# Two-layer decoder: attention, fp8 linear, gated scan, soft expert routing

A Trainium2 kernel in raw Bass, and a series of changes to it. Each change is traced through the code, then its result is given.

The kernel keeps the activations of 16 batches of 128 tokens in `m.x` and runs one stage after another on it: `load_block`, the narrow and wide attentions, `fp8_linear`, `gated_scan`, `route`, `experts` and `combine`. Each stage opens an `nc.Block()` with one instruction stream per engine and its own semaphores from `Sems`. Inside a stage the streams form a software pipeline over batches or experts, in most stages partly unrolled and partly in a register loop driven by `walk` or `run`, with two-slot buffers chosen by the parity `p` or `q`. The tensor engine fills PSUM, the scalar and vector engines copy it out, the Pool engine prepares masked operands, and counted waits order every hand-over and every reuse of a slot. In `experts`, the Gelu bias of each expert is first copied by the vector engine into the two-slot buffer `b1`.

## The inputs

The reference program's inputs, by name, type and shape:

~~~text
x: float32 [16, 128, 128]
ctx_1024: float32 [16, 77, 128]
mask_SxS2_bk1: bool [128, 77]
L0_attn_Wq: float32 [128, 128]
L0_attn_Wk: float32 [128, 128]
L0_attn_Wv: float32 [128, 128]
L0_attn_Wo: float32 [128, 128]
L0_xattn_W_q: float32 [128, 1024]
L0_xattn_W_k: float32 [128, 1024]
L0_xattn_W_v: float32 [128, 1024]
L0_xattn_W_o: float32 [1024, 128]
L0_ffn_weight: float32 [128, 128]
L0_ffn_bias: float32 [128]
L1_attn_Wg: float32 [128, 128]
L1_attn_bg: float32 [128]
L1_attn_Wv: float32 [128, 128]
L1_attn_bv: float32 [128]
L1_attn_Wd: float32 [128, 128]
L1_attn_bd: float32 [128]
L1_xattn_Wq: float32 [128, 128]
L1_xattn_bq: float32 [128]
L1_xattn_Wk: float32 [128, 128]
L1_xattn_bk: float32 [128]
L1_xattn_Wv: float32 [128, 128]
L1_xattn_bv: float32 [128]
L1_xattn_Wo: float32 [128, 128]
L1_xattn_bo: float32 [128]
L1_ffn_norm_gamma: float32 [128]
L1_ffn_slot_norm_gamma: float32 [128]
L1_ffn_slot_embeds: float32 [8, 64, 128]
L1_ffn_w1: float32 [8, 128, 512]
L1_ffn_b1: float32 [8, 512]
L1_ffn_w2: float32 [8, 512, 128]
L1_ffn_b2: float32 [8, 128]
~~~

## The kernel

This version passes the check below. Parts that the changes do not touch are left out, as marked.

~~~python
from contextlib import ExitStack
from types import SimpleNamespace
import numpy as np
import concourse.bass as bass
from concourse import mybir
F32, BF16, F16, I32, U8 = (mybir.dt.float32, mybir.dt.bfloat16, mybir.dt.float16, mybir.dt.int32, mybir.dt.uint8)
FP8 = mybir.dt.float8e4
ALU = mybir.AluOpType
ACT = mybir.ActivationFunctionType
AX = mybir.AxisListType
B, S, D = 16, 128, 128
H, DK = 16, 8
HD = 64
C2 = 77
NG, HG = 4, 4
NCH = H * HD // 128
E, SL, HID = 8, 64, 512
NHC = HID // 128
ES = E * SL
EPS = 1e-5
MASKED = -float(2.0 ** 100)
RSQRT_MAGIC = 1597463007.0
ROWS = ["L1_attn_bg", "L1_attn_bv", "L1_attn_bd", "L1_xattn_bq", "L1_ffn_norm_gamma", "L1_ffn_slot_norm_gamma"]
BG, BV, BD, BQ, GAMMA, SGAMMA, B1 = range(7)
def wait(eng, sem, value):
    if isinstance(value, int) and value <= 0:
        return
    eng.wait_ge(sem, value)
def valid(b):
    return not isinstance(b, int) or 0 <= b < B
def walk(eng, n, lo, hi, body):
# ... lines 32 to 34 left out
    with eng.Fori(lo // 2, hi // 2) as r:
        body(2 * r, 0)
        body(2 * r + 1, 1)
    for t in range(hi, n):
        body(t, t % 2)
def Sems(nc, ctx, prefix, names):
    return SimpleNamespace(**{n: ctx.enter_context(nc.semaphore(f"{prefix}_{n}")) for n in names.split()})
def rsqrt(dve, link, y, v, t):
    link(dve.tensor_scalar(y.bitcast(I32), v.bitcast(I32), 1, None, ALU.logical_shift_right))
    link(dve.tensor_scalar(y.bitcast(I32), y.bitcast(I32), -1.0, RSQRT_MAGIC, ALU.mult, ALU.add))
    for _ in range(4):
        link(dve.tensor_tensor(t, y, y, ALU.mult))
        link(dve.tensor_tensor(t, t, v, ALU.mult))
# ... lines 48 to 64 left out
def normalise(dve, m, out, b, **how):
    return dve.tensor_scalar(out, m.x[:, b, :], m.mv[:, b, 0:1], m.rstd[:, bass.ds(b, 1)], ALU.subtract, ALU.mult, **how)
def load_block(nc, ctx, m, d):
    s = Sems(nc, ctx, "ld", "x0 x1 x2 x3 ctx ident small self_w cross_w keys_w prep stats ctx_t ctx_tc vec_t vec_c wt wt_c "
             "kT kTc sn sn_t sn_c bf rot slots mask")
    s_x = (s.x0, s.x1, s.x2, s.x3)
    KB = 4
    kraw = B // KB * (NCH + 1)
    with ExitStack() as tmp, nc.Block() as block:
        sb = lambda n, sh, dt: tmp.enter_context(nc.sbuf_tensor(n, sh, dt))
        ps = [tmp.enter_context(nc.psum_tensor(f"ld_ps{i}", [128, 512], F32)) for i in range(4)]
        ctx_raw = sb("ctx_raw", [C2, B, D], F32)
        vec_rows = sb("vec_rows", [len(ROWS) + E * NHC, 128], F32)
        w_raw = sb("ffn_w_raw", [128, 128], F32)
        w_clip = sb("ffn_w_clip", [128, 2, 128], F32)
        w8 = sb("ffn_w8", [128, 2, 128], FP8)
        w_val = sb("ffn_w_val", [128, 2, 128], F32)
        w_big = sb("ffn_w_big", [128, 128], F32)
        wk_wide = sb("wk_wide", [128, H * HD], F32)
# ... lines 84 to 92 left out
        def _(sp):
            for g in range(4):
                sp.dma_start(m.x[:, 4 * g:4 * g + 4, :], d.x[4 * g:4 * g + 4].rearrange("b t f -> t b f")).then_inc(s_x[g], 16)
            sp.dma_start(ctx_raw[:, :, :], d.ctx_1024.rearrange("b k f -> k b f")).then_inc(s.ctx, 16)
            sp.dma_start(wk_wide[:, :], d.L0_xattn_W_k).then_inc(s.keys_w, 16)
            sp.dma_start(wk_narrow[:, :], d.L1_xattn_Wk).then_inc(s.keys_w, 16)
            sp.dma_start(bk_row[:, :], d.L1_xattn_bk.rearrange("(a n) -> a n", a=1)).then_inc(s.keys_w, 16)
            sp.dma_start(slots[:, :, :], d.L1_ffn_slot_embeds.rearrange("(c e) s f -> (e s) c f", c=4)).then_inc(s.slots, 16)
            sp.dma_start(m.wq_wide[:, :], d.L0_xattn_W_q).then_inc(m.s_weights, 16)
            sp.dma_start(m.wv_wide[:, :], d.L0_xattn_W_v).then_inc(m.s_weights, 16)
            sp.dma_start(m.wo_wide[:, :, :], d.L0_xattn_W_o.rearrange("(c p) f -> p c f", p=128)).then_inc(m.s_weights, 16)
            for dst, src in ((m.wg, d.L1_attn_Wg), (m.wvs, d.L1_attn_Wv), (m.wd, d.L1_attn_Wd), (m.wq1, d.L1_xattn_Wq),
                             (m.wv1, d.L1_xattn_Wv), (m.wo1, d.L1_xattn_Wo)):
                sp.dma_start(dst[:, :], src).then_inc(m.s_weights, 16)
        @block.scalar
        def _(act):
# ... lines 109 to 112 left out
            act.dma_start(m.wv0[:, :], d.L0_attn_Wv).then_inc(m.s_weights, 16)
            act.dma_start(m.wo0[:, :], d.L0_attn_Wo).then_inc(m.s_weights, 16)
            act.dma_start(m.headmask[:, :, :], d.headmask).then_inc(m.s_weights, 16)
            act.dma_start(w_raw[:, :], d.L0_ffn_weight).then_inc(s.small, 16)
            act.dma_start(m.ffn_bias[:, :], d.L0_ffn_bias.partition_broadcast(128)).then_inc(m.s_weights, 16)
            act.dma_start(mask8[:, :], d.mask_SxS2_bk1).then_inc(s.mask, 16)
            for i, n in enumerate(ROWS):
                act.dma_start(vec_rows[i:i + 1, :], d.rows[n].rearrange("(a n) -> a n", a=1)).then_inc(s.cross_w, 16)
            act.dma_start(vec_rows[len(ROWS):, :], d.L1_ffn_b1.rearrange("e (c p) -> (e c) p", p=128)).then_inc(s.cross_w, 16)
            act.dma_start(m.bv1[:, :], d.L1_xattn_bv.rearrange("(a n) -> a n", a=1)).then_inc(m.s_weights, 16)
            act.dma_start(m.bo1[:, :], d.L1_xattn_bo.rearrange("(a n) -> a n", a=1)).then_inc(m.s_weights, 16)
            for g in range(4):
                act.wait_ge(s.ctx_t, g + 1)
                act.activation(m.ctxT[:, 4 * g:4 * g + 4, :], ps[g % 2][:, 0:4 * C2].rearrange("p (b k) -> p b k", b=4),
                               ACT.Copy).then_inc(s.ctx_tc, 1)
            act.wait_ge(s.vec_t, 1)
            act.activation(m.vec[:, :], ps[2][:, 0:len(ROWS) + E * NHC], ACT.Copy).then_inc(s.vec_c, 1)
            for i in range(kraw):
                g, c = divmod(i, NCH + 1)
                act.wait_ge(s.kT, i + 1)
                src = ps[i % 2][:, 0:KB * C2].rearrange("p (b k) -> p b k", b=KB)
                dst = m.kT_wide[:, KB * g:KB * g + KB, c, :] if c < NCH else m.kT1[:, KB * g:KB * g + KB, :]
                act.activation(dst, src, ACT.Copy).then_inc(s.kTc, 1)
            act.wait_ge(s.wt, 1)
            act.activation(m.ffn_wT[:, :], ps[2][:, 0:128], ACT.Copy).then_inc(s.wt_c, 1)
            act.wait_ge(s.sn_t, 1)
            act.wait_ge(s.prep, 7)
            act.activation(m.snT[:, :], ps[3][:, :], ACT.Copy, scale=m.gg[:, 0:1]).then_inc(s.sn_c, 1)
        @block.tensor
        def _(pe):
            pe.wait_ge(s.ident, 16)
            pe.wait_ge(s.ctx, 16)
            for g in range(4):
                wait(pe, s.ctx_tc, g - 1)
                for i in range(4):
                    ins = pe.transpose(ps[g % 2][:, i * C2:(i + 1) * C2], ctx_raw[:, 4 * g + i, :], m.ident[0:C2, 0:C2])
                ins.then_inc(s.ctx_t, 1)
            pe.wait_ge(s.cross_w, 16 * (len(ROWS) + 1))
            n = len(ROWS) + E * NHC
            pe.transpose(ps[2][:, 0:n], vec_rows[:, :], m.ident[0:n, 0:n]).then_inc(s.vec_t, 1)
            pe.wait_ge(s.keys_w, 48)
            pe.wait_ge(s.ctx_tc, 4)
            pe.wait_ge(s.prep, 1)
            for i in range(kraw):
                g, c = divmod(i, NCH + 1)
# ... lines 158 to 163 left out
                ins.then_inc(s.kT, 1)
            pe.wait_ge(s.vec_c, 1)
            pe.wait_ge(s.prep, 5)
            pe.transpose(ps[2][:, 0:128], w_val[:, 0, :], m.ident[:, :]).then_inc(s.wt, 1)
            pe.wait_ge(s.prep, 6)
            for c in range(4):
                ins = pe.transpose(ps[3][:, c * 128:(c + 1) * 128], slots2[:, c, :], m.ident[:, :])
            ins.then_inc(s.sn_t, 1)
        @block.gpsimd
        def _(pool):
            pool.memset(m.causal[:, :, :], 0.0).then_inc(s.mask, 1)
            pool.wait_ge(s.mask, 17)
            pool.affine_select(out=m.causal[:, :, :], in_=m.causal[:, :, :], compare_op=ALU.is_ge, fill=MASKED, base=0,
                               pattern=[[0, HG], [-1, 128]], channel_multiplier=1).then_inc(m.s_causal, 1)
        @block.vector
        def _(dve):
# ... lines 180 to 184 left out
            for i in range(2):
                w = m.wqk[:, i, :].rearrange("p (n two) -> p n two", two=2)
                r = m.wqk[:, 2 + i, :].rearrange("p (n two) -> p n two", two=2)
                dve.tensor_scalar(r[:, :, 0], w[:, :, 1], -1.0, None, ALU.mult).then_inc(s.rot, 1)
                dve.tensor_copy(r[:, :, 1], w[:, :, 0]).then_inc(s.rot, 1)
            for b in range(B):
# ... lines 191 to 209 left out
            dve.tensor_tensor(slots2[:, :, :], slots[:, :, :], rs[:, :].unsqueeze(2).broadcast_to([128, 4, 128]),
                              ALU.mult).then_inc(s.prep, 1)
            dve.wait_ge(s.vec_c, 1)
            dve.tensor_tensor(m.gg[:, :], m.vec[:, GAMMA:GAMMA + 1], m.vec[:, SGAMMA:SGAMMA + 1], ALU.mult).then_inc(s.prep, 1)
            dve.tensor_scalar(m.half_b[:, 0:1], m.vec[:, BG:BG + 1], 0.5, None, ALU.mult).then_inc(s.bf, 1)
            dve.tensor_scalar(m.half_b[:, 1:2], m.vec[:, BD:BD + 1], 0.5, None, ALU.mult).then_inc(s.bf, 1)
            dve.tensor_scalar(m.half_b[:, 2:3], m.vec[:, BQ:BQ + 1], float(DK) ** -0.5, None, ALU.mult).then_inc(s.bf, 1)
            dve.wait_ge(s.mask, 17)
            for i in range(HG):
                dve.tensor_scalar(m.xmask[:, i, :], mask8[:, :], MASKED, None, ALU.mult).then_inc(s.bf, 1)
            dve.wait_ge(s.stats, B)
            dve.wait_ge(s.bf, 4 + HG)
            dve.wait_ge(s.rot, 4)
def narrow_attention(nc, ctx, m, name, K, cross):
    s = Sems(nc, ctx, name, "xn xt xtc proj rope1 q km vp v sc mx sub ex pt ptc pv rec nrm ot otc y res stats ctxc")
    wv, wo = (m.wv1, m.wo1) if cross else (m.wv0, m.wo0)
    with ExitStack() as tmp, nc.Block() as block:
        sb = lambda n, sh, dt=F32: tmp.enter_context(nc.sbuf_tensor(f"{name}_{n}", sh, dt))
        pb = lambda n, sh, dt=F32: tmp.enter_context(nc.psum_tensor(f"{name}_{n}", sh, dt))
# ... lines 229 to 242 left out
        O = pO[:, 0:H * (DK + 1)].rearrange("p (h w) -> p h w", h=H)
        SC = lambda g: pS[g % 2][:, :, :].rearrange("p a b -> p (a b)")[:, 0:HG * K].rearrange("p (a b) -> p a b", a=HG)
        N = B + 3
        LO, HI = 6, 16
# ... lines 247 to 360 left out
        def _(pool):
            def body(t, p):
                if not valid(t):
                    return
                if cross:
                    wait(pool, s.vp, t - 1)
                    pool.tensor_copy(cur[:, p, :], m.ctxT[:, t, :]).then_inc(s.ctxc, 1)
                    k = m.kT1[:, t, :]
                else:
                    wait(pool, s.q, t + 1)
                    k = qk[:, p, 1, :]
                wait(pool, s.sc, 4 * (t - 1))
                pool.tensor_tensor(kmask[:, p, :, :], k.unsqueeze(1).broadcast_to([128, HG, K]), m.headmask[:, :, 0:K],
                                   ALU.mult).then_inc(s.km, 1)
            walk(pool, B, LO, HI, body)
        @block.scalar
        def _(act):
            act.wait_ge(m.s_ones, m.ones_base + 2)
            def body(t, p):
                for g in range(NG):
# ... lines 381 to 383 left out
                    if valid(bt):
                        v = 4 * bt + gt
                        wait(act, s.pt, v + 1)
                        wait(act, s.pv, v - 1)
                        act.activation(probT[:, g % 2, :, :], pT[g % 2][0:K, :, :], ACT.Copy).then_inc(s.ptc, 1)
                    if valid(b):
                        wait(act, s.sub, u + 1)
                        act.activation(prob[:, g % 2, :, :], prob[:, g % 2, :, :], ACT.Exp).then_inc(s.ex, 1)
                    if g == 0 and valid(t):
                        wait(act, s.xt, t + 1)
                        wait(act, s.vp, t - 1)
                        wait(act, s.proj, t - 1)
                        act.activation(xnT[:, p, :], pVX[:, 0, :], ACT.Copy).then_inc(s.xtc, 1)
                    if g == 1 and valid(t - 3):
                        wait(act, s.ot, t - 2)
                        wait(act, s.y, t - 3)
                        act.activation(attT[:, :], pY[:, 0, :], ACT.Copy).then_inc(s.otc, 1)
                    if g == 2 and valid(t):
                        wait(act, s.vp, t + 1)
                        wait(act, s.pv, 4 * (t - 1))
                        act.activation(vx[:, p, :, 0:DK], pVX[0:K, 1, :].rearrange("p (h w) -> p h w", h=H),
                                       ACT.Copy).then_inc(s.v, 1)
                        if cross:
                            wait(act, s.proj, t + 1)
# ... lines 408 to 412 left out
def wide_attention(nc, ctx, m):
    name, K = "wide", C2
    s = Sems(nc, ctx, name, "xn xt xtc qv qve km ctxc sc mx sub ex pt ptc pv rec nrm ot otc y res stats zero")
    with ExitStack() as tmp, nc.Block() as block:
        sb = lambda n, sh, dt=F32: tmp.enter_context(nc.sbuf_tensor(f"{name}_{n}", sh, dt))
        pb = lambda n, sh, dt=F32: tmp.enter_context(nc.psum_tensor(f"{name}_{n}", sh, dt))
# ... lines 419 to 430 left out
        O = pO[:, 0:HG * (HD + 1)].rearrange("p (h w) -> p h w", h=HG)
        Y = pY[:, 0:128]
        SC = lambda g: pS[g % 2][:, 0:HG * K].rearrange("p (a b) -> p a b", a=HG)
        N = B + 4
        LO, HI = 6, 16
        def group(t, g, lag):
            back = (g - lag) // NG
            return t - 1 + back, (g - lag) % NG
        @block.tensor
        def _(pe):
            pe.wait_ge(s.zero, 2)
            def body(t, p):
                for g in range(NG):
                    b, q = t - 1, (p + 1) % 2
                    u = 4 * b + g
                    if valid(b):
                        if g == 0:
                            wait(pe, s.km, 2 * b + 2)
                            wait(pe, s.qve, 4 * b + 2)
                        wait(pe, s.sub, u - 1)
                        for i in range(2):
                            c = 2 * g + i
                            pe.matmul(pS[g % 2][:, 2 * K * i:2 * K * (i + 1)], qT[:, q, c, :], kblk[:, q, c, :, :],
                                      start=i == 0, stop=False, skip_group_check=True)
                        pe.matmul(SC(g), m.ident16[:, :], m.xmask[:, :, :], start=False, stop=True,
                                  skip_group_check=True).then_inc(s.sc, 1)
                    if g == 0 and valid(t):
                        wait(pe, s.xn, t + 1)
# ... lines 459 to 471 left out
                    if valid(bp):
                        v = 4 * bp + gp
                        wait(pe, s.ptc, v + 1)
                        if gp == 0:
                            wait(pe, s.qve, 4 * bp + 4)
                        wait(pe, s.nrm, v)
                        qp = q if g == 3 else p
                        for i in range(HG):
                            ins = pe.matmul(O[:, i, :], probT[:, gp % 2, i, :], vx[:, qp, HG * gp + i, :], start=True, stop=True)
                        ins.then_inc(s.pv, 1)
                    bo, go = group(t, g, 4)
                    if valid(bo):
# ... lines 484 to 497 left out
                        if gy == 0:
                            wait(pe, s.res, by)
                        for i in range(2):
                            ins = pe.matmul(Y, attT[:, gy % 2, i, :], m.wo_wide[:, 2 * gy + i, :],
                                            start=gy == 0 and i == 0, stop=gy == 3 and i == 1)
                        ins.then_inc(s.y, 1)
                    if g == 0:
                        bv, k, pv = t - 1, 3, (p + 1) % 2
                    else:
                        bv, k, pv = t, g - 1, p
                    if valid(bv):
                        if k == 0:
                            wait(pe, s.xtc, t + 1)
                        if k == 2:
                            wait(pe, s.ctxc, t + 1)
                        wait(pe, s.qve, 4 * bv + k)
                        if k >= 2:
                            half = 512 * (k - 2)
                            ins = pe.matmul(pQV[0:K, :], cur[:, pv, :], m.wv_wide[:, half:half + 512], start=True, stop=True)
                        else:
                            for i in range(4):
                                c = 4 * k + i
                                ins = pe.matmul(pQV[:, 128 * i:128 * i + 128], m.wq_wide[:, 128 * c:128 * c + 128],
                                                xnT[:, p, :], start=True, stop=True)
                        ins.then_inc(s.qv, 1)
            walk(pe, N, LO, HI, body)
        @block.vector
        def _(dve):
            for q in range(2):
                dve.memset(kblk[:, q, :, :, :], 0.0).then_inc(s.zero, 1)
                dve.memset(vx[:, q, :, HD:HD + 1], 1.0).then_inc(s.rec, 1)
            row_scale(dve, m)
            dve.wait_ge(s.rec, 2)
            def body(t, p):
# ... lines 532 to 534 left out
                for g in range(NG):
# ... lines 536 to 538 left out
                        wait(dve, s.sc, u + 1)
                        dve.tensor_reduce(mx[:, g % 2, :], SC(g), AX.X, ALU.max).then_inc(s.mx, 1)
                        wait(dve, s.mx, u + 1)
                        wait(dve, s.pt, u - 1)
                        dve.tensor_tensor(prob[:, g % 2, :, :], SC(g), mx[:, g % 2, :].unsqueeze(2).broadcast_to([128, HG, K]),
                                          ALU.subtract).then_inc(s.sub, 1)
                    bv, k, pv = (t - 1, 3, (p + 1) % 2) if g == 0 else (t, 2, p)
                    if g in (0, 3) and valid(bv):
                        wait(dve, s.qv, 4 * bv + k + 1)
                        if g == 3:
                            wait(dve, s.pv, 4 * (t - 1))
                        dve.tensor_copy(vx[:, pv, 8 * (k - 2):8 * (k - 2) + 8, 0:HD],
                                        pQV[0:K, :].rearrange("p (h w) -> p h w", h=8)).then_inc(s.qve, 1)
                    bp, gp = group(t, g, 3)
                    if valid(bp):
                        v = 4 * bp + gp
                        wait(dve, s.pv, v + 1)
                        dve.reciprocal(rec[:, gp % 2, :], O[:, :, HD]).then_inc(s.rec, 1)
                        wait(dve, s.rec, v + 3)
                        wait(dve, s.ot, v - 1)
                        dve.tensor_tensor(att[:, gp % 2, :, :], O[:, :, 0:HD],
                                          rec[:, gp % 2, :].unsqueeze(2).broadcast_to([128, HG, HD]), ALU.mult).then_inc(s.nrm, 1)
                    if g == 1 and valid(t - 3):
                        b3 = t - 3
# ... lines 563 to 569 left out
        def _(pool):
            pool.wait_ge(s.zero, 2)
            def body(t, p):
                if not valid(t):
                    return
                wait(pool, s.qv, 4 * (t - 1))
                wait(pool, s.km, 2 * t)
                pool.tensor_copy(cur[:, p, :], m.ctxT[:, t, :]).then_inc(s.ctxc, 1)
                wait(pool, s.sc, 4 * (t - 1))
                wait(pool, s.ctxc, t + 1)
                for i in range(2):
                    rows = slice(64 * i, 64 * i + 64)
                    wait(pool, s.km, 2 * t + i)
                    pool.tensor_copy(kblk[rows, p, :, i, :], m.kT_wide[rows, t, :, :]).then_inc(s.km, 1)
            walk(pool, B, LO, HI, body)
        @block.scalar
        def _(act):
            def body(t, p):
                for g in range(NG):
                    b = t - 1
                    u = 4 * b + g
                    if g == 0 and valid(t):
                        wait(act, s.xt, t + 1)
                        wait(act, s.qv, 4 * (t - 2) + 2)
                        act.activation(xnT[:, p, :], pR[:, 0, :], ACT.Copy).then_inc(s.xtc, 1)
                    bt, gt = group(t, g, 2)
                    if valid(bt):
                        v = 4 * bt + gt
                        wait(act, s.pt, v + 1)
                        wait(act, s.pv, v - 1)
                        act.activation(probT[:, g % 2, :, :], pT[g % 2][0:K, :, :], ACT.Copy).then_inc(s.ptc, 1)
                    if valid(b):
                        wait(act, s.sub, u + 1)
                        act.activation(prob[:, g % 2, :, :], prob[:, g % 2, :, :], ACT.Exp).then_inc(s.ex, 1)
                    bo, go = group(t, g, 4)
                    if valid(bo):
                        v = 4 * bo + go
                        wait(act, s.ot, v + 1)
                        wait(act, s.y, v - 1)
                        act.activation(attT[:, go % 2, :, :], pR[:, 1:3, :], ACT.Copy).then_inc(s.otc, 1)
                    if g in (1, 2) and valid(t):
                        wait(act, s.qv, 4 * t + g)
                        wait(act, s.sc, 4 * (t - 1))
                        act.activation(qT[:, p, 4 * (g - 1):4 * g, :], pQV[:, :].rearrange("p (c n) -> p c n", c=4),
                                       ACT.Copy, scale=float(HD) ** -0.5).then_inc(s.qve, 1)
            walk(act, N, LO, HI, body)
def fp8_linear(nc, ctx, m):
    s = Sems(nc, ctx, "lin", "x8 xb xt xtc y yc yb res stats")
    G = 4
    NS = B // G
    with ExitStack() as tmp, nc.Block() as block:
        sb = lambda n, sh, dt=F32: tmp.enter_context(nc.sbuf_tensor(f"lin_{n}", sh, dt))
        x8, xb, xbT = sb("x8", [128, 2, G, 128], FP8), sb("xb", [128, 2, G, 128], BF16), sb("xbT", [128, 2, G, 128], BF16)
        y16, yb = sb("y16", [128, 2, G, 128], F16), sb("yb", [128, 2, G, 128])
        pX = [tmp.enter_context(nc.psum_tensor(f"lin_pX{i}", [128, 2 * G, 128], BF16)) for i in range(2)]
        pY = [tmp.enter_context(nc.psum_tensor(f"lin_pY{i}", [128, G, 128], F32)) for i in range(2)]
        @block.tensor
        def _(pe):
            for t in range(NS + 1):
                if t < NS:
                    wait(pe, s.xb, t + 1)
                    wait(pe, s.xtc, t - 1)
                    for i in range(G):
                        ins = pe.transpose(pX[t % 2][:, i, :], xb[:, t % 2, i, :], m.ident16[:, :])
                    ins.then_inc(s.xt, 1)
                if t >= 1:
                    q = (t - 1) % 2
                    wait(pe, s.xtc, t)
                    wait(pe, s.yc, t - 2)
                    for i in range(G):
                        ins = pe.matmul(pY[q][:, i, :], xbT[:, q, i, :], m.ffn_wT[:, :], start=True, stop=True)
                    ins.then_inc(s.y, 1)
        @block.scalar
        def _(act):
            for t in range(NS + 1):
                if t < NS:
                    wait(act, s.xt, t + 1)
                    wait(act, s.y, t - 1)
                    act.activation(xbT[:, t % 2, :, :], pX[t % 2][:, 0:G, :], ACT.Copy).then_inc(s.xtc, 1)
                if t >= 1:
                    q = (t - 1) % 2
                    wait(act, s.y, t)
                    wait(act, s.yb, t - 2)
                    act.activation(y16[:, q, :, :], pY[q][:, :, :], ACT.Copy).then_inc(s.yc, 1)
        @block.gpsimd
        def _(pool):
            for t in range(NS):
                q = t % 2
                wait(pool, s.yc, t + 1)
                wait(pool, s.res, t - 1)
                pool.tensor_tensor(yb[:, q, :, :], y16[:, q, :, :], m.ffn_bias[:, :].unsqueeze(1).broadcast_to([128, G, 128]),
                                   ALU.add).then_inc(s.yb, 1)
        @block.vector
        def _(dve):
            row_scale(dve, m)
            for t in range(NS + 2):
                if t < NS:
                    for i in range(G):
                        ins = normalise(dve, m, x8[:, t % 2, i, :], G * t + i, saturate=False)
                    ins.then_inc(s.x8, 1)
                    wait(dve, s.x8, t + 1)
                    wait(dve, s.xt, t - 1)
                    dve.tensor_copy(xb[:, t % 2, :, :], x8[:, t % 2, :, :]).then_inc(s.xb, 1)
                if t >= 2:
                    k, rows = t - 2, slice(G * (t - 2), G * (t - 1))
                    wait(dve, s.yb, k + 1)
                    dve.tensor_tensor(m.x[:, rows, :], m.x[:, rows, :], yb[:, k % 2, :, :], ALU.add).then_inc(s.res, 1)
                    wait(dve, s.res, k + 1)
                    for i in range(G):
                        row_stats(dve, m, s.stats, G * k + i)
            dve.wait_ge(s.stats, B)
def gated_scan(nc, ctx, m):
    s = Sems(nc, ctx, "scan", "xn xt xtc pr th in2 h ht res stats")
    with ExitStack() as tmp, nc.Block() as block:
        sb = lambda n, sh, dt=F32: tmp.enter_context(nc.sbuf_tensor(f"scan_{n}", sh, dt))
        pb = lambda n, sh, dt=F32: tmp.enter_context(nc.psum_tensor(f"scan_{n}", sh, dt))
# ... lines 686 to 690 left out
        N, LO, HI = B + 3, 6, 16
        @block.tensor
        def _(pe):
            def body(t, p):
                if valid(t):
                    wait(pe, s.xn, t + 1)
                    wait(pe, s.xtc, t - 1)
                    pe.transpose(pX[p][:, 0:128], xn[:, p, :], m.ident[:, :]).then_inc(s.xt, 1)
                b, q = t - 1, (p + 1) % 2
                if valid(b):
                    wait(pe, s.xtc, b + 1)
                    wait(pe, s.th, b - 1)
                    for i, w in enumerate((m.wg, m.wvs, m.wd)):
                        ins = pe.matmul(pG[q][:, i, :], w[:, :], xnT[:, q, :], start=True, stop=True)
                    ins.then_inc(s.pr, 1)
                b = t - 3
                if valid(b):
                    wait(pe, s.h, b + 1)
                    wait(pe, s.res, b - 1)
                    pe.transpose(pH[q][:, 0:128], h[:, q, :], m.ident[:, :]).then_inc(s.ht, 1)
            walk(pe, N, LO, HI, body)
        @block.scalar
        def _(act):
            def body(t, p):
                if valid(t):
                    wait(act, s.xt, t + 1)
                    wait(act, s.pr, t - 1)
                    act.activation(xnT[:, p, :], pX[p][:, 0:128], ACT.Copy).then_inc(s.xtc, 1)
                b, q = t - 1, (p + 1) % 2
                if valid(b):
                    wait(act, s.pr, b + 1)
                    wait(act, s.in2, 2 * (b - 1))
                    act.activation(th[:, q, 0, :], pG[q][:, 0, :], ACT.Tanh, bias=m.half_b[:, 0:1], scale=0.5)
                    act.activation(th[:, q, 1, :], pG[q][:, 1, :], ACT.Tanh, bias=m.vec[:, BV:BV + 1])
                    act.activation(th[:, q, 2, :], pG[q][:, 2, :], ACT.Tanh, bias=m.half_b[:, 1:2], scale=0.5).then_inc(s.th, 1)
            walk(act, N, LO, HI, body)
# ... lines 727 to 729 left out
            def body(t, p):
                if valid(t):
                    wait(dve, s.xt, t - 1)
                    normalise(dve, m, xn[:, p, :], t).then_inc(s.xn, 1)
                b, q = t - 2, p
                if valid(b):
                    wait(dve, s.th, b + 1)
                    wait(dve, s.h, b - 1)
                    dve.scalar_tensor_tensor(out=inp[:, q, :], in0=th[:, q, 0, :], scalar=1.0, in1=th[:, q, 1, :],
                                             op0=ALU.add, op1=ALU.mult).then_inc(s.in2, 1)
                    dve.tensor_scalar(a[:, q, :], th[:, q, 2, :], 0.499, 0.5, ALU.mult, ALU.add).then_inc(s.in2, 1)
                    wait(dve, s.in2, 2 * b + 2)
                    wait(dve, s.ht, b - 1)
                    dve.tensor_tensor_scan(h[:, q, :], a[:, q, :], inp[:, q, :], 0.0, ALU.mult, ALU.add).then_inc(s.h, 1)
                b, q = t - 3, (p + 1) % 2
                if valid(b):
                    wait(dve, s.ht, b + 1)
                    dve.scalar_tensor_tensor(out=m.x[:, b, :], in0=pH[q][:, 0:128], scalar=0.5, in1=m.x[:, b, :],
                                             op0=ALU.mult, op1=ALU.add).then_inc(s.res, 1)
                    wait(dve, s.res, b + 1)
                    row_stats(dve, m, s.stats, b)
            walk(dve, N, LO, HI, body)
            dve.wait_ge(s.stats, B)
def route(nc, ctx, m):
    s = Sems(nc, ctx, "rt", "xn xt xtc lg lt mc md sub exc exd sd rd dn dt dtc sl slc rs")
    with ExitStack() as tmp, nc.Block() as block:
        sb = lambda n, sh, dt=F32: tmp.enter_context(nc.sbuf_tensor(f"rt_{n}", sh, dt))
        pb = lambda n: tmp.enter_context(nc.psum_tensor(f"rt_{n}", [128, 4, 128], F32))
# ... lines 758 to 764 left out
        N, LO, HI = B + 3, 6, 16
        @block.tensor
        def _(pe):
            def body(t, p):
# ... lines 769 to 789 left out
                if valid(b):
                    wait(pe, s.dtc, b + 1)
                    wait(pe, s.slc, b)
                    wait(pe, s.rs, b + 1)
                    pe.matmul(flat(pSl), m.xkeep[:, q, :], disp[:, q, :], start=True, stop=True).then_inc(s.sl, 1)
            walk(pe, N, LO, HI, body)
        @block.vector
        def _(dve):
# ... lines 798 to 805 left out
            def body(t, p):
# ... lines 807 to 810 left out
                if valid(b):
# ... lines 812 to 814 left out
                    wait(dve, s.exc, b - 1)
                    dve.tensor_reduce(mc[:, q:q + 1], flat(pL[q]), AX.X, ALU.max, negate=True).then_inc(s.mc, 1)
                    wait(dve, s.md, b + 1)
                    wait(dve, s.dt, b - 1)
# ... lines 819 to 830 left out
                if valid(b):
                    wait(dve, s.sl, b + 1)
                    dve.tensor_scalar(m.slotsT[:, :, b, :], flat(pSl).rearrange("p (e s) -> p e s", e=E),
                                      m.vec[:, GAMMA:GAMMA + 1], None, ALU.mult).then_inc(s.slc, 1)
            walk(dve, N, LO, HI, body)
            dve.wait_ge(s.slc, B)
        @block.scalar
        def _(act):
            def body(t, p):
                if valid(t):
                    wait(act, s.xt, t + 1)
                    wait(act, s.lg, t - 1)
                    act.activation(xnT[:, p, :], pX[:, 0, :], ACT.Copy).then_inc(s.xtc, 1)
                b, q = t - 2, p
                if valid(b):
                    wait(act, s.dt, b + 1)
                    wait(act, s.sl, b - 1)
                    act.activation(disp[:, q, :], flat(pD), ACT.Copy).then_inc(s.dtc, 1)
                b, q = t - 1, (p + 1) % 2
                if valid(b):
                    wait(act, s.mc, b + 1)
                    wait(act, s.sub, b + 1)
                    act.activation(dispT[:, q, :, :], dispT[:, q, :, :], ACT.Exp).then_inc(s.exd, 1)
                    act.activation(m.comb[:, :, b, :], flat(pL[q]).rearrange("p (e s) -> p e s", e=E), ACT.Exp, bias=mc[:, q:q + 1],
                                   accum_out=m.comb_sum[:, bass.ds(b, 1)]).then_inc(s.exc, 1)
            walk(act, N, LO, HI, body)
def experts(nc, ctx, m, d):
    s = Sems(nc, ctx, "ex", "h hc eo eoc b1 w1a w1b w2a w2b b2")
    NS = B * SL
    NQ = B // 2
    with ExitStack() as tmp, nc.Block() as block:
        sb = lambda n, sh, dt=F32: tmp.enter_context(nc.sbuf_tensor(f"ex_{n}", sh, dt))
        w1, w2 = sb("w1", [128, 2, HID]), sb("w2", [128, 2, NHC, 128])
        b2 = sb("b2", [128, E, 128])
        b1 = sb("b1", [128, 2, NHC])
        hT = sb("hT", [128, 2, NHC, NS])
        pH = [tmp.enter_context(nc.psum_tensor(f"ex_pH{i}", [128, 512], F32)) for i in range(4)]
        pE = [tmp.enter_context(nc.psum_tensor(f"ex_pE{i}", [128, 4, 128], F32)) for i in range(2)]
        w1s, w2s = (s.w1a, s.w1b), (s.w2a, s.w2b)
        def run(eng, body):
            body(0, 0)
            body(1, 1)
            with eng.Fori(1, E // 2) as r:
                body(2 * r, 0)
                body(2 * r + 1, 1)
            body(E, 0)
        inside = lambda e: not isinstance(e, int) or 0 <= e < E
        @block.sync
        def _(sp):
            sp.dma_start(b2[:, :, :], d.L1_ffn_b2.partition_broadcast(128)).then_inc(s.b2, 16)
            def body(e, q):
                if inside(e):
                    wait(sp, s.h, 8 * (e - 1))
                    sp.dma_start(w1[:, q, :], d.L1_ffn_w1[e]).then_inc(w1s[q], 16)
                    wait(sp, s.eo, 2 * (e - 1))
                    sp.dma_start(w2[:, q, :, :], d.L1_ffn_w2[e].rearrange("(c p) f -> p c f", p=128)).then_inc(w2s[q], 16)
            run(sp, body)
        @block.tensor
        def _(pe):
            def body(e, q):
                if inside(e):
                    wait(pe, w1s[q], 8 * (e - q) + 16)
                    for c in range(NHC):
                        for k in range(2):
                            n = 2 * c + k
                            wait(pe, s.hc, 8 * e + n - 3)
                            pe.matmul(pH[n % 4][:, :], w1[:, q, 128 * c:128 * c + 128],
                                      m.slotsT[:, e, 8 * k:8 * k + 8, :], start=True, stop=True).then_inc(s.h, 1)
                e1, q1 = e - 1, (q + 1) % 2
                if inside(e1):
                    wait(pe, w2s[q1], 8 * (e1 - q1) + 16)
                    wait(pe, s.hc, 8 * e1 + 8)
                    for r in range(2):
                        wait(pe, s.eoc, 2 * e1 + r - 1)
                        for j in range(4):
                            k = 4 * r + j
                            for c in range(NHC):
                                ins = pe.matmul(pE[r][:, j, :], hT[:, q1, c, 128 * k:128 * k + 128], w2[:, q1, c, :],
                                                start=c == 0, stop=c == NHC - 1)
                        ins.then_inc(s.eo, 1)
            run(pe, body)
        @block.scalar
        def _(act):
            def body(e, q):
                if inside(e):
                    wait(act, s.eo, 2 * (e - 1))
                    wait(act, s.b1, e + 1)
                    for c in range(NHC):
                        for k in range(2):
                            n = 2 * c + k
                            wait(act, s.h, 8 * e + n + 1)
                            act.activation(hT[:, q, c, 512 * k:512 * k + 512], pH[n % 4][:, :], ACT.Gelu,
                                           bias=b1[:, q, c:c + 1]).then_inc(s.hc, 1)
            run(act, body)
        @block.vector
        def _(dve):
            dve.wait_ge(s.b2, 16)
            def body(e, q):
                if inside(e):
                    wait(dve, s.hc, 8 * (e - 1))
                    dve.tensor_copy(b1[:, q, :], m.b1[:, e, :]).then_inc(s.b1, 1)
                e1 = e - 1
                if inside(e1):
                    for r in range(2):
                        wait(dve, s.eo, 2 * e1 + r + 1)
                        dve.tensor_tensor(m.eo[:, e1, 4 * r:4 * r + 4, :], pE[r][:, :, :],
                                          b2[:, e1, :].unsqueeze(1).broadcast_to([128, 4, 128]), ALU.add).then_inc(s.eoc, 1)
            run(dve, body)
            dve.wait_ge(s.eoc, 2 * E)
def combine(nc, ctx, m, out):
    s = Sems(nc, ctx, "cb", "rc ct ctc y res out")
    NQ = B // 2
    with ExitStack() as tmp, nc.Block() as block:
        sb = lambda n, sh, dt=F32: tmp.enter_context(nc.sbuf_tensor(f"cb_{n}", sh, dt))
        pb = lambda n: tmp.enter_context(nc.psum_tensor(f"cb_{n}", [128, 4, 128], F32))
# ... lines 946 to 950 left out
        def _(pe):
            for k in range(NQ + 1):
                if k < NQ:
                    for r in range(2):
                        n = 2 * k + r
                        wait(pe, s.ctc, n - 3)
                        for j in range(4):
                            e = 4 * r + j
                            ins = pe.transpose(pC[n % 4][:, j, :], m.comb[:, e, 2 * k:2 * k + 2, :], m.ident[:, :])
                        ins.then_inc(s.ct, 1)
                if k >= 1:
                    kk = k - 1
                    wait(pe, s.ctc, 2 * kk + 2)
                    for i in range(2):
                        b = 2 * kk + i
                        wait(pe, s.res, b - 3)
                        rows = slice(SL * i, SL * i + SL)
                        for e in range(E):
                            ins = pe.matmul(pY[b % 4][:, 0, :], combT[rows, kk % 2, e, :], m.eo[rows, e, kk, :],
                                            start=e == 0, stop=e == E - 1)
                        ins.then_inc(s.y, 1)
        @block.scalar
        def _(act):
            for n in range(2 * NQ):
                k, r = divmod(n, 2)
                act.wait_ge(s.ct, n + 1)
                wait(act, s.y, 2 * (k - 1))
                act.activation(combT[:, k % 2, 4 * r:4 * r + 4, :], pC[n % 4][:, :, :], ACT.Copy).then_inc(s.ctc, 1)
        @block.vector
        def _(dve):
            dve.reciprocal(rc[:, :], m.comb_sum[:, :]).then_inc(s.rc, 1)
            dve.wait_ge(s.rc, 1)
            for b in range(B):
                dve.wait_ge(s.y, b + 1)
                dve.scalar_tensor_tensor(out=res[:, b, :], in0=pY[b % 4][:, 0, :], scalar=rc[:, b:b + 1], in1=m.x[:, b, :],
                                         op0=ALU.mult, op1=ALU.add).then_inc(s.res, 1)
        @block.sync
        def _(sp):
            for k in range(4):
                sp.wait_ge(s.res, 4 * k + 4)
                sp.dma_start(out[4 * k:4 * k + 4].rearrange("b t f -> t b f"), res[:, 4 * k:4 * k + 4, :]).then_inc(s.out, 16)
            sp.wait_ge(s.out, 64)
def decoder_program(nc, d, out):
    d.rows = {"L1_attn_bg": d.L1_attn_bg, "L1_attn_bv": d.L1_attn_bv, "L1_attn_bd": d.L1_attn_bd, "L1_xattn_bq": d.L1_xattn_bq,
              "L1_ffn_norm_gamma": d.L1_ffn_norm_gamma, "L1_ffn_slot_norm_gamma": d.L1_ffn_slot_norm_gamma}
    ctx = ExitStack()
    with ctx:
        m = SimpleNamespace()
        sb = lambda n, sh, dt=F32: ctx.enter_context(nc.sbuf_tensor(n, sh, dt))
        sem = lambda n: ctx.enter_context(nc.semaphore(n))
        m.x = sb("x", [128, B, 128])
        m.mv, m.bn = sb("mv", [128, B, 2]), sb("bn", [128, B, 6])
        m.rstd, m.veps, m.tmp16 = sb("rstd", [128, B]), sb("veps", [128, B]), sb("tmp16", [128, B])
        m.ident, m.ident16, m.ones = sb("ident_s", [128, 128]), sb("ident16", [128, 128], BF16), sb("ones", [128, 4 * C2])
        m.vec = sb("vec", [128, len(ROWS) + E * NHC])
        m.b1 = m.vec[:, B1:].rearrange("p (e c) -> p e c", c=NHC)
        m.half_b, m.gg = sb("half_b", [128, 3]), sb("gg", [128, 1])
        m.snT = sb("snT", [128, ES])
        m.ffn_wT, m.ffn_bias = sb("ffn_wT", [128, 128], BF16), sb("ffn_bias", [128, 128])
        m.wg, m.wvs, m.wd = sb("wg", [128, 128]), sb("wvs", [128, 128]), sb("wd", [128, 128])
        m.wq1, m.wv1, m.wo1 = sb("wq1", [128, 128]), sb("wv1", [128, 128]), sb("wo1", [128, 128])
# ... lines 1012 to 1016 left out
        with ExitStack() as attn:
            sa = lambda n, sh, dt=F32: attn.enter_context(nc.sbuf_tensor(n, sh, dt))
# ... lines 1019 to 1021 left out
            with ExitStack() as first:
                sf = lambda n, sh, dt=F32: first.enter_context(nc.sbuf_tensor(n, sh, dt))
# ... lines 1024 to 1041 left out
def shape_constants():
# ... lines 1043 to 1048 left out
    for i, table in enumerate((cos, sin)):
        rope[:, i, 0] = np.tile(table, (H, 1)) * scale
        rope[:, i, 1] = np.tile(table, (H, 1))
# ... lines 1052 to 1054 left out
_INS = ["x", "ctx_1024", "mask_SxS2_bk1", "L0_attn_Wq", "L0_attn_Wk", "L0_attn_Wv", "L0_attn_Wo", "L0_xattn_W_q",
# ... lines 1056 to 1059 left out
def kernel(**inputs):
# ... lines 1061 to 1065 left out
    for name in _INS + sorted(consts):
        a = np.ascontiguousarray(consts[name] if name in consts else inputs[name])
        arrays[f"in_{name}_dram"] = a
        dtype = U8 if a.dtype == np.bool_ else mybir.dt.from_np(a.dtype)
        aps[name] = nc.dram_tensor(f"in_{name}_dram", a.shape, dtype, kind="ExternalInput").ap()
    out = nc.dram_tensor("out_0_dram", (B, S, D), F32, kind="ExternalOutput").ap()
    decoder_program(nc, SimpleNamespace(**aps), out)
    r = _run(nc, [arrays], core_ids=[0])
    return r.results[0]["out_0_dram"]
~~~

## The check

Each version is built for the chip and then run in the instruction-level simulator with its race detector on. The run must end, and the outputs must be finite and agree with the reference within bounds. A version can fail by a data race (a PSUM bank conflict among them), a semaphore race, a deadlock, NaN or inf, wrong values, a read of memory that it has not written, or a refusal by the build. The simulator fills memory that was never written with NaN and refuses most reads of bytes that still belong to an earlier tile.

## Change 1, to the kernel above

~~~diff
--- before.py
+++ after.py
@@ -914,13 +914,12 @@
             def body(e, q):
                 if inside(e):
                     wait(act, s.eo, 2 * (e - 1))
-                    wait(act, s.b1, e + 1)
                     for c in range(NHC):
                         for k in range(2):
                             n = 2 * c + k
                             wait(act, s.h, 8 * e + n + 1)
                             act.activation(hT[:, q, c, 512 * k:512 * k + 512], pH[n % 4][:, :], ACT.Gelu,
-                                           bias=b1[:, q, c:c + 1]).then_inc(s.hc, 1)
+                                           bias=m.b1[:, e, c:c + 1]).then_inc(s.hc, 1)
             run(act, body)
         @block.vector
         def _(dve):
~~~

The change gives the Gelu activation in `experts` its bias straight from `m.b1[:, e, c:c + 1]` and drops the scalar engine's wait on `s.b1`, while the vector engine still copies into `b1`. Two things are to be checked: whether the bias operand can be addressed with `e` a loop register, and whether the remaining copies into `b1` and increments of `s.b1` are safe with no waiter.

`m.b1` is the view `m.vec[:, B1:].rearrange("p (e c) -> p e c", c=NHC)`, so `m.b1[:, e, c:c + 1]` is one value per partition. The vector engine's `tensor_copy` already indexes this view with the loop register `e`, and the Trainium skill's ScalarE page allows a [128,1] pointer operand as bias. The operand can be addressed.

The vector engine still writes `b1[:, q, :]`, which has two slots. `body(0, 0)` writes slot 0, and the first loop trip, with `e` equal to 2, writes the same 16 bytes per partition again. The wait in front of it, `wait(dve, s.hc, 8 * (e - 1))`, asks for 8. Those increments come from expert 0's Gelus, which now wait for `s.h` and no longer for `s.b1`. The `s.eo` counts 1 and 2 awaited in between come from matmuls that follow the same `s.hc`.

No wait therefore carries the completion of the first copy, and issue order on the vector queue does not supply it. The two writes of slot 0 race. `b1` has no reader left, so on a chip no output would change; the race detector's rule is what breaks.

Verdict: it fails with a data race.

Result: the version failed with a data race.

~~~text
RaceCondition: Single-core race (core 0)
WRITE(ex_b1) without proper synchronization with prior op WRITE(ex_b1) which is DVE instruction #1384, but this WRITE is only synchronized with DVE instructions through #1383.
Prior Instruction I-7176 : DVE TensorCopy wait:S[ex_b2]>=16 out=[dt.float32@ex_b1_set:[[8, 128], [1, 4]]] in=[dt.float32@vec_set+6:[[38, 128], [1, 4]]]  update:S[ex_b1]++1
Current Instruction I-7194 : DVE TensorCopy out=[dt.float32@ex_b1_set:[[8, 128], [1, 4]]] in=[dt.float32@vec_set:R[DVE_tmp_7201][[38, 128], [1, 4]]]  update:S[ex_b1]++1
~~~

## Change 2, to the kernel above

~~~diff
--- before.py
+++ after.py
@@ -862,7 +862,6 @@
         sb = lambda n, sh, dt=F32: tmp.enter_context(nc.sbuf_tensor(f"ex_{n}", sh, dt))
         w1, w2 = sb("w1", [128, 2, HID]), sb("w2", [128, 2, NHC, 128])
         b2 = sb("b2", [128, E, 128])
-        b1 = sb("b1", [128, 2, NHC])
         hT = sb("hT", [128, 2, NHC, NS])
         pH = [tmp.enter_context(nc.psum_tensor(f"ex_pH{i}", [128, 512], F32)) for i in range(4)]
         pE = [tmp.enter_context(nc.psum_tensor(f"ex_pE{i}", [128, 4, 128], F32)) for i in range(2)]
@@ -875,6 +874,8 @@
                 body(2 * r + 1, 1)
             body(E, 0)
         inside = lambda e: not isinstance(e, int) or 0 <= e < E
+        def half(e, q):
+            return (e - q) // 2 + 1 if isinstance(e, int) else None
         @block.sync
         def _(sp):
             sp.dma_start(b2[:, :, :], d.L1_ffn_b2.partition_broadcast(128)).then_inc(s.b2, 16)
@@ -914,21 +915,17 @@
             def body(e, q):
                 if inside(e):
                     wait(act, s.eo, 2 * (e - 1))
-                    wait(act, s.b1, e + 1)
                     for c in range(NHC):
                         for k in range(2):
                             n = 2 * c + k
                             wait(act, s.h, 8 * e + n + 1)
                             act.activation(hT[:, q, c, 512 * k:512 * k + 512], pH[n % 4][:, :], ACT.Gelu,
-                                           bias=b1[:, q, c:c + 1]).then_inc(s.hc, 1)
+                                           bias=m.b1[:, e, c:c + 1]).then_inc(s.hc, 1)
             run(act, body)
         @block.vector
         def _(dve):
             dve.wait_ge(s.b2, 16)
             def body(e, q):
-                if inside(e):
-                    wait(dve, s.hc, 8 * (e - 1))
-                    dve.tensor_copy(b1[:, q, :], m.b1[:, e, :]).then_inc(s.b1, 1)
                 e1 = e - 1
                 if inside(e1):
                     for r in range(2):
~~~

The change removes the `b1` buffer, its vector-engine copy and the wait on `s.b1`, reads the Gelu bias from `m.b1` at index `e`, and adds an uncalled helper `half`. Two things are to be checked: whether the vector engine's remaining waits order its `pE` reads without the removed wait on `s.hc`, and whether the bias operand can be addressed with `e` a loop register.

Each expert adds two to `s.eo`: the group for (`e1`, `r`) brings it to `2 * e1 + r + 1`, the count that `wait(dve, s.eo, 2 * e1 + r + 1)` asks for before the add reads `pE[r]`. The increment sits on the last matmul of the group, and the Trainium skill's TensorE page has matmuls complete in program order. Before refilling `pE[r]`, the tensor engine waits for `s.eoc` at `2 * e1 + r - 1`, which is the add of expert `e1 - 1` on that `r`. The removed `s.hc` wait stood before the copy into `b1`, and that buffer is gone. The `pE` reads stay ordered in both directions.

`m.b1[:, e, c:c + 1]` is column 6 + 4e + c of `m.vec`; expert 7 with `c` 3 gives 37, the last of 38. It is a [128,1] operand indexed by `e` just as the deleted copy indexed the view. `load_block` fills `m.vec`, and the scalar engine's `act.wait_ge(s.prep, 7)` covers `m.gg`, computed after `dve.wait_ge(s.vec_c, 1)`. The bias is written and addressable. `half` emits nothing.

Verdict: it passes the check.

Result: the version passed the check.

## Change 3, to the kernel above

~~~diff
--- before.py
+++ after.py
@@ -542,12 +542,11 @@
                         wait(dve, s.pt, u - 1)
                         dve.tensor_tensor(prob[:, g % 2, :, :], SC(g), mx[:, g % 2, :].unsqueeze(2).broadcast_to([128, HG, K]),
                                           ALU.subtract).then_inc(s.sub, 1)
-                    bv, k, pv = (t - 1, 3, (p + 1) % 2) if g == 0 else (t, 2, p)
-                    if g in (0, 3) and valid(bv):
-                        wait(dve, s.qv, 4 * bv + k + 1)
-                        if g == 3:
+                    if g in (0, 3) and valid(t):
+                        wait(dve, s.qv, 4 * t + g + 1)
+                        if g == 0:
                             wait(dve, s.pv, 4 * (t - 1))
-                        dve.tensor_copy(vx[:, pv, 8 * (k - 2):8 * (k - 2) + 8, 0:HD],
+                        dve.tensor_copy(vx[:, p, 8 * (g // 3):8 * (g // 3) + 8, 0:HD],
                                         pQV[0:K, :].rearrange("p (h w) -> p h w", h=8)).then_inc(s.qve, 1)
                     bp, gp = group(t, g, 3)
                     if valid(bp):
@@ -590,7 +589,7 @@
                     u = 4 * b + g
                     if g == 0 and valid(t):
                         wait(act, s.xt, t + 1)
-                        wait(act, s.qv, 4 * (t - 2) + 2)
+                        wait(act, s.qv, 4 * (t - 2) + 3)
                         act.activation(xnT[:, p, :], pR[:, 0, :], ACT.Copy).then_inc(s.xtc, 1)
                     bt, gt = group(t, g, 2)
                     if valid(bt):
~~~

The change makes the vector engine copy both halves of `vx` within iteration `t`, at `g == 0` and `g == 3`, and raises one scalar-engine wait on `s.qv`. Two things are to be checked: whether `pQV` holds the matching V half when `s.qv` reaches `4 * t + g + 1`, and whether the `s.pv` wait at `g == 0` can be met while the vector engine stands there.

The tensor engine's lines are untouched. For each batch `k` runs 0 to 3: two Q products at `g` 1 and 2, V half 0 at `g` 3, and V half 1 at `g` 0 of the next iteration. For batch 0, `s.qv` at 1 therefore marks Q half 0. At `t` 0 and `g` 0 the vector engine now waits for `4 * t + g + 1`, which is 1, and copies `pQV` into `vx`. At `g` 1 the scalar engine's `wait(act, s.qv, 4 * t + g)` also asks for 1 and copies `pQV` into `qT`.

One increment releases both readers, and neither waits for the other. The Trainium skill's PSUM page makes two engines on one bank and quadrant a collision, reads included. This is an unordered bank conflict, and `vx` receives Q instead of V.

The `s.pv` wait is a second fault. At `t` 2, `g` 0 it asks for 4. The fourth increment follows `wait(pe, s.nrm, v)` with `v` 3, but `s.nrm` stands at 1, and the next normalisations lie below this wait. That circle cannot open, but the conflict at `t` 0 is met first.

Verdict: it fails with a data race.

Result: the version failed with a data race.

~~~text
PsumBankConflict: PSUM bank conflict (core 0): Activation READ(wide_pQV) and the earlier DVE READ(wide_pQV) both use PSUM bank 4, partitions 0-31, and nothing orders them: the earlier instruction is DVE instruction #396 and engine Activation is only synchronized with DVE instructions through #395. Two engines may not access one 2048-byte PSUM bank within the same 32-partition quadrant at the same time, reads included and whether or not their bytes overlap (here partitions 0-76 on DVE and 0-127 on Activation): the bank is one single-ported RAM per partition and the hardware does not arbitrate. On trn2 the NEFF runs to completion and NRT reports TRAINIUM_NC_ERROR_TYPE_PSUM_COLLISION (NRT_EXEC_COMPLETED_WITH_ERR, code 1004), a colliding read can return corrupted data and a colliding Activation or DVE write is mostly dropped; measured for every pairing of a PE write, an Activation read or write and a DVE read or write in one block, clean across quadrants and across banks. Order the two with a semaphore wait, or put them on different banks. (neuron-cc's scheduler fences such pairs, in a pass concourse does not run; Tile serializes the accesses to each PSUM bank.)
[cut]
~~~
